# A change to a kernel

A Trainium2 kernel in Tile. Each change is traced through the code before it is run; then its result is given, and at the end why.

## The inputs

From the reference program:

~~~python
kernel_name = 'mk_perceiver_d2_seqx_r4_699a8a'
~~~

The reference program's inputs, by name, type and shape:

~~~text
x: float32 [16, 64, 256]
ctx_1024: float32 [16, 1024, 256]
fside_BxS2_0: float32 [16, 1024]
mask_BxS2_bf0: bool [16, 1024]
mask_BxS2_bk0: bool [16, 1024]
L0_xattn_Wq: float32 [256, 256]
L0_xattn_bq: float32 [256]
L0_xattn_Wkv: float32 [256, 512]
L0_xattn_bkv: float32 [512]
L0_xattn_Wout: float32 [256, 256]
L0_xattn_bout: float32 [256]
L0_attn_Wq: float32 [256, 256]
L0_attn_bq: float32 [256]
L0_attn_Wk: float32 [256, 256]
L0_attn_bk: float32 [256]
L0_attn_Wv: float32 [256, 256]
L0_attn_bv: float32 [256]
L0_ffn_w_router: float32 [256, 8]
L0_ffn_w1: float32 [8, 256, 1024]
L0_ffn_w2: float32 [8, 1024, 256]
L0_ffn_bias: float32 [1, 1, 256]
L1_xattn_Wq_w: float32 [256, 256]
L1_xattn_Wq_b: float32 [256]
L1_xattn_Wkv_w: float32 [512, 256]
L1_xattn_Wkv_b: float32 [512]
L1_xattn_out_w: float32 [256, 256]
L1_xattn_out_b: float32 [256]
L1_attn_w_qkv: float32 [256, 768]
L1_attn_w_proj: float32 [256, 256]
L1_attn_b_proj: float32 [256]
L1_ffn_w_gate: float32 [704, 256]
L1_ffn_w_up: float32 [704, 256]
L1_ffn_w_down: float32 [256, 704]
~~~

## The kernel

This version passes the check below. Parts that the changes do not touch are left out, as marked.

~~~python
from contextlib import ExitStack, contextmanager
import numpy as np
import concourse.bass as bass
import concourse.tile as tile
from concourse import mybir
from concourse._compat import with_exitstack
F32 = mybir.dt.float32
I32 = mybir.dt.int32
U32 = mybir.dt.uint32
U8 = mybir.dt.uint8
AF = mybir.ActivationFunctionType
ALU = mybir.AluOpType
AX = mybir.AxisListType
PSUM = bass.MemoryType.PSUM
DRAM = bass.MemoryType.DRAM
P = 128
B, SQ, SK, D = 16, 64, 1024, 256
H, HD = 16, 16
T = B * SQ
NT = T // P
KC = D // P
E, CAP, FF = 8, 256, 1024
NI = 704
BLK = 16
EPS = 1e-5
BIG = 1e30
_CONSTS = {}
# ... lines 28 to 48 left out
NCONST = _n
COLB = ("L0_xattn_bq", "L0_xattn_bk", "L0_xattn_bv", "L0_attn_bq", "L0_attn_bk", "L1_xattn_bq", "L1_xattn_bk", "L1_xattn_bv")
ROWB = ("L0_xattn_bout", "L0_attn_bv", "L0_ffn_bias", "L1_xattn_out_b", "L1_attn_b_proj")
def _constants():
    c = np.zeros((P, NCONST), np.float32)
    def put(name, value):
        a, b = _CONSTS[name]
        c[:, a:b] = value
# ... lines 57 to 95 left out
def kernel_body(ctx: ExitStack, tc: tile.TileContext, a: dict, out: bass.AP):
    nc = tc.nc
    cpool = ctx.enter_context(tc.tile_pool(name="cpool", bufs=1))
    xpool = ctx.enter_context(tc.tile_pool(name="xpool", bufs=1))
    small = ctx.enter_context(tc.tile_pool(name="small", bufs=3))
    dram = ctx.enter_context(tc.tile_pool(name="dram", bufs=1, space=DRAM))
    psum = {}
    @contextmanager
    def banks(own, lent=0):
        with ExitStack() as st:
            psum["w"] = st.enter_context(tc.tile_pool(name="ps_w", bufs=8 - own - lent, space=PSUM))
            if own:
                psum["o"] = st.enter_context(tc.tile_pool(name="ps_o", bufs=own, space=PSUM))
            yield
    def bank():
        return psum["w"].tile([P, 512], F32, name="psw")
    consts = cpool.tile([P, NCONST], F32, name="consts")
    nc.gpsimd.dma_start(consts, a["consts"])
    def const(name):
        lo, hi = _CONSTS[name]
        return consts[:, lo:hi]
    ident = const("ident")
    eps = const("eps")
    xf = a["x"].rearrange("b s d -> (b s) d")
    of = out.rearrange("b s d -> (b s) d")
    x = [xpool.tile([P, D], F32, name=f"x_{n}") for n in range(NT)]
    colb = cpool.tile([P, KC * len(COLB)], F32, name="colb")
    rowb = cpool.tile([P, D * len(ROWB)], F32, name="rowb")
    def colbias(name, dt):
        j = KC * COLB.index(name) + dt
        return colb[:, j : j + 1]
    def rowbias(name):
        j = D * ROWB.index(name)
        return rowb[:, j : j + D]
    first_layer = ExitStack()
    wpool = first_layer.enter_context(tc.tile_pool(name="wpool", bufs=1))
    def weight(name, cols, eng, pool=cpool):
        w = pool.tile([P, KC, cols], F32, name=f"w_{name}")
        eng.dma_start(w, a[name].rearrange("(c p) n -> p c n", p=P))
        return w
    w0kv = weight("L0_xattn_Wkv", 2 * D, nc.scalar, wpool)
    nc.scalar.dma_start(colb, a["colb"])
    nc.scalar.dma_start(x[0], xf[:P, :])
    w0q = weight("L0_xattn_Wq", D, nc.scalar, wpool)
    for n in range(1, NT):
        nc.scalar.dma_start(x[n], xf[n * P : (n + 1) * P, :])
    w0o = weight("L0_xattn_Wout", D, nc.scalar, wpool)
    nc.scalar.dma_start(rowb, a["rowb"].partition_broadcast(P))
    later = []
    def later_weight(name, cols, pool=cpool):
        w = pool.tile([P, KC, cols], F32, name=f"w_{name}")
        later.append((w, name))
        return w
    wa = [later_weight(f"L0_attn_{s}", D, wpool) for s in ("Wq", "Wk", "Wv")]
    wr = later_weight("L0_ffn_w_router", E, wpool)
    w1q = later_weight("L1_xattn_Wq_w", D)
    w1kv = later_weight("L1_xattn_Wkv_w", 2 * D)
# ... lines 153 to 155 left out
    turn = [0]
    def evacuate(dst, src, vector=None):
        turn[0] += 1
        if turn[0] % 2 if vector is None else vector:
            nc.vector.tensor_copy(dst, src)
        else:
            nc.scalar.copy(dst, src)
    def layernorm(pool):
        mv = small.tile([P, NT, 2], F32, name="mv")
        for n in range(NT):
            st = small.tile([P, 6], F32, name="bnst")
            nc.vector.bn_stats(st, x[n])
            nc.vector.bn_aggr(mv[:, n, :], st)
        sd = small.tile([P, NT], F32, name="sd")
        nc.scalar.activation(sd, mv[:, :, 1], AF.Sqrt, bias=eps)
        rstd = small.tile([P, NT], F32, name="rstd")
        nc.vector.reciprocal(rstd, sd)
        xn = pool.tile([P, NT, D], F32, name="xn")
        for n in range(NT):
            nc.vector.tensor_scalar(
                xn[:, n, :], x[n], mv[:, n, 0:1], rstd[:, n : n + 1], ALU.subtract, ALU.mult
            )
        return xn
    def layernorm_rows(pool, n):
        st = small.tile([P, 6], F32, name="bnst")
        nc.vector.bn_stats(st, x[n])
        mv = small.tile([P, 2], F32, name="mvr")
        nc.vector.bn_aggr(mv, st)
        va = small.tile([P, 1], F32, name="var")
        nc.vector.tensor_scalar(va, mv[:, 1:2], EPS, None, ALU.add)
        half = small.tile([P, 1], I32, name="half")
        nc.vector.tensor_scalar(half, va.bitcast(I32), 1, None, ALU.logical_shift_right)
        r = small.tile([P, 1], F32, name="rsd")
        nc.vector.tensor_scalar(r.bitcast(I32), half, -1.0, 1597463007.0, ALU.mult, ALU.add)
        t = small.tile([P, 1], F32, name="nwt")
        for _ in range(3):
            nc.gpsimd.tensor_scalar(t, r, va, r, ALU.mult, ALU.mult)
            nc.gpsimd.tensor_scalar(t, t, -0.5, 1.5, ALU.mult, ALU.add)
            nc.gpsimd.tensor_tensor(r, r, t, ALU.mult)
        xn = pool.tile([P, D], F32, name="xnr")
        nc.vector.tensor_scalar(xn, x[n], mv[:, 0:1], r, ALU.subtract, ALU.mult)
        return xn
    def transposed_rows(pool, xn, vector=None):
        pt = bank()
        for c in range(KC):
            nc.tensor.transpose(pt[:, c * P : (c + 1) * P], xn[:, c * P : (c + 1) * P], ident)
        xT = pool.tile([P, KC, P], F32, name="xTr")
        evacuate(xT, pt[:, : 2 * P].rearrange("p (c t) -> p c t", c=KC), vector)
        return xT
    def transposed(pool, xn, name, regroup=False):
        xT = pool.tile([P, KC, T], F32, name=name)
        for n in range(0, NT, 2):
            pt = bank()
            for c in range(KC):
                for j in range(2):
                    nc.tensor.transpose(
                        pt[:, (2 * c + j) * P : (2 * c + j + 1) * P],
                        xn[:, n + j, c * P : (c + 1) * P],
                        ident,
                    )
            if regroup:
                for c in range(KC):
                    evacuate(
                        xT[:, c, :].rearrange("p (s b) -> p b s", b=B)[:, 2 * n : 2 * n + 4, :],
                        pt[:, c * 256 : (c + 1) * 256].rearrange("p (b s) -> p b s", s=SQ),
                    )
            else:
                evacuate(xT[:, :, n * P : (n + 2) * P], pt.rearrange("p (c t) -> p c t", c=KC))
        return xT
    def project_rows(n, oT, w, bias):
        pm = bank()
        for c in range(KC):
            nc.tensor.matmul(pm[:, :D], oT[:, c, :], w[:, c, :], start=(c == 0), stop=(c == KC - 1))
        t = small.tile([P, D], F32, name="prow")
        nc.vector.tensor_tensor(t, pm[:, :D], bias, ALU.add)
        nc.gpsimd.tensor_tensor(x[n], x[n], t, ALU.add)
    def cross_attention(layer, wq, wkv, wo, bq, bk, bv, bo, mask, keep, bias, after, ready):
        with ExitStack() as st:
            two = st.enter_context(tc.tile_pool(name=f"xa2_{layer}", bufs=2))
            ctxT, negb, kT, v, qm = {}, {}, {}, {}, {}
            NP = H // 2
            NK = SK // P
            def load(b):
                if b in ready:
                    kT[b] = two.tile([P, KC, SK], F32, name="kT")
                    nc.sync.dma_start(kT[b], ready[b][0])
                    v[b] = two.tile([P, NK, D], F32, name="v")
                    nc.sync.dma_start(v[b], ready[b][1])
                else:
                    ctxT[b] = two.tile([P, KC, SK], F32, name="ctxT")
                    nc.sync.dma_start(ctxT[b], a["ctxT"][b].rearrange("(c p) k -> p c k", p=P))
                m8 = two.tile([P, SK], U8, name="m8")
                nc.sync.dma_start(m8, a[mask][b].partition_broadcast(P))
                nb = two.tile([P, SK], F32, name="negb")
                if keep:
                    nc.gpsimd.tensor_scalar(nb, m8, -BIG, BIG, ALU.mult, ALU.add)
                else:
                    nc.gpsimd.tensor_scalar(nb, m8, BIG, 0.0, ALU.mult, ALU.add)
                if bias is not None:
                    for h in range(2):
                        cols = slice(h * 512, (h + 1) * 512)
                        ab = two.tile([P, 512], F32, name="ab")
                        nc.sync.dma_start(ab, a[bias][b, cols].partition_broadcast(P))
                        nc.gpsimd.tensor_tensor(nb[:, cols], nb[:, cols], ab, ALU.subtract)
                negb[b] = nb
            def project(b, step, vector=None):
                if step == 0:
                    kT[b] = two.tile([P, KC, SK], F32, name="kT")
                    v[b] = two.tile([P, NK, D], F32, name="v")
# ... lines 265 to 279 left out
                else:
                    k = 2 * (step - 4)
                    for j in range(2):
                        for c in range(KC):
# ... lines 284 to 289 left out
                            )
                    evacuate(v[b][:, k : k + 2, :], pm.rearrange("p (k d) -> p k d", k=2), vector)
            def queries(n):
                xn = layernorm_rows(two, n)
                yield
                yield
                xT = transposed_rows(two, xn)
                yield
                pm = bank()
                for dt in range(KC):
                    for c in range(KC):
                        nc.tensor.matmul(
                            pm[:, dt * P : (dt + 1) * P],
                            wq[:, c, dt * P : (dt + 1) * P],
                            xT[:, c, :],
                            start=(c == 0),
                            stop=(c == KC - 1),
                        )
                qm[n] = two.tile([P, KC, 2, 2, SQ], F32, name="qm")
                for dt in range(KC):
                    for j in range(2):
                        nc.vector.tensor_scalar(
                            qm[n][:, dt, :, j, :],
                            pm[:, dt * P : (dt + 1) * P].rearrange("p (b q) -> p b q", q=SQ),
                            colbias(bq, dt),
                            const("parq")[:, j : j + 1],
                            ALU.add,
                            ALU.mult,
                        )
            wide = st.enter_context(tc.tile_pool(name=f"xa3_{layer}", bufs=8))
            turned = st.enter_context(tc.tile_pool(name=f"xa4_{layer}", bufs=8))
            slots = [(b, dt, hf) for b in range(B) for dt in range(KC) for hf in range(2)]
            mn, sums, es, eT, po, osb = {}, {}, {}, {}, {}, {}
            NG = 4
            def scores(b, dt, hf):
                if dt == 0 and hf == 0:
                    mn[b] = two.tile([P, 2, NP], F32, name="mn")
                    sums[b] = two.tile([P, NP], F32, name="sums")
                if hf == 0:
                    for g in range(NG):
                        es[b, dt, g] = wide.tile([P, SK], F32, name="e")
# ... lines 331 to 358 left out
            def transpose_keys(b, dt, k, vector):
                pt = bank()
                for g in range(NG):
                    nc.tensor.transpose(
                        pt[:, g * P : (g + 1) * P], es[b, dt, g][:, k * P : (k + 1) * P], ident
                    )
                eT[b, dt, k] = turned.tile([P, NG, P], F32, name="eT")
                evacuate(eT[b, dt, k], pt.rearrange("p (g q) -> p g q", g=NG), vector)
            def attend(b, dt, k):
                if dt == 0 and k == 0:
                    po[b] = psum["o"].tile([P, KC, P], F32, name="pso")
                e = eT.pop((b, dt, k))
                for g in range(NG):
                    pr = dt * NG + g
                    nc.tensor.matmul(
                        po[b][32 * g : 32 * g + 32, dt, :],
                        v[b][:, k, pr * 32 : (pr + 1) * 32],
                        e[:, g, :],
# ... lines 377 to 379 left out
            def outputs(b):
                n, half = b // 2, b % 2
                ot = two.tile([P, KC, P], F32, name="ot")
                evacuate(ot, po.pop(b))
                yield
                rec = two.tile([P, NP], F32, name="rec")
                nc.vector.reciprocal(rec, sums[b])
                if half == 0:
                    osb[n] = two.tile([P, NP, 2, HD], F32, name="osb")
                pq = bank()
                for c in range(KC):
                    nc.tensor.transpose(pq[:, c * P : (c + 1) * P], ot[:, c, :], ident)
                pov = pq[:, :D].rearrange("p (r j d) -> p r j d", j=2, d=HD)
                for j in range(2):
                    nc.vector.tensor_tensor(
                        osb[n][half * SQ : (half + 1) * SQ, :, j, :],
                        pov[j * SQ : (j + 1) * SQ, :, j, :],
                        rec[j * SQ : (j + 1) * SQ, :].unsqueeze(2).to_broadcast([SQ, NP, HD]),
                        ALU.mult,
                    )
                if half == 0:
                    return
                yield
                pt = bank()
                rows = osb[n].rearrange("p r j d -> p (r j d)")
                for c in range(KC):
                    nc.tensor.transpose(pt[:, c * P : (c + 1) * P], rows[:, c * P : (c + 1) * P], ident)
                oT = two.tile([P, KC, P], F32, name="oT")
                for c in range(KC):
                    nc.vector.tensor_scalar(
                        oT[:, c, :], pt[:, c * P : (c + 1) * P], colbias(bv, c), None, ALU.add
                    )
                yield
                project_rows(n, oT, wo, rowbias(bo))
            steps = [None if b in ready else (b, step) for b in range(B) for step in range(NP)][NP:]
            chains = []
            def advance():
                for o in list(chains):
                    if next(o, o) is o:
                        chains.remove(o)
            def end(b):
                yield from outputs(b)
                if b % 2 == 1:
                    yield from after(b // 2, two)
            load(0)
            with tc.manual_schedule(engines={mybir.EngineType.PE}):
                chains.append(queries(0))
                if 0 not in ready:
                    project(0, 0)
                    advance()
                    project(0, 1)
                while chains:
                    advance()
                load(1)
                scores(*slots[0])
# ... lines 435 to 438 left out
                for i in range(len(slots) + 1):
                    vector = i % 2 == 1
                    if i + 2 < len(slots):
                        scores(*slots[i + 2])
                    for part in range(2):
                        step = steps.pop(0) if steps else None
                        if step:
                            project(*step, vector)
                        if i < len(slots):
                            b, dt, hf = slots[i]
                            for k in (4 * hf + 2 * part, 4 * hf + 2 * part + 1):
                                transpose_keys(b, dt, k, vector)
                        advance()
                    if i > 0:
                        b, dt, hf = slots[i - 1]
                        for k in range(4 * hf, 4 * hf + 4):
                            attend(b, dt, k)
                        if dt == KC - 1 and hf == 1:
                            chains.append(end(b))
                            next(chains[-1])
                    if i % 4 == 0 and i // 4 + 2 < B:
                        load(i // 4 + 2)
                        if i == 4:
# ... lines 462 to 469 left out
    def finish_rows(n, oT):
        pt = bank()
        for c in range(KC):
            nc.tensor.transpose(pt[:, c * P : (c + 1) * P], oT[:, c, n * P : (n + 1) * P], ident)
        nc.vector.tensor_tensor(x[n], pt[:, :D], x[n], ALU.add)
    def make_ahead(b, pool):
        ctx_b = pool.tile([P, KC, SK], F32, name="actx")
        nc.sync.dma_start(ctx_b, a["ctxT"][b].rearrange("(c p) k -> p c k", p=P))
        kd = dram.tile([P, KC, SK], F32, name=f"kd{b}")
        vd = dram.tile([P, SK // P, D], F32, name=f"vd{b}")
        for dt in range(KC):
            ks = pool.tile([P, 2 * 512], F32, name="astage")
            for hf in range(2):
                cols = slice(hf * 512, (hf + 1) * 512)
                pm = psum["f"].tile([P, 512], F32, name="psf")
# ... lines 485 to 497 left out
        for k in range(0, SK // P, 4):
            vs = pool.tile([P, 2 * 512], F32, name="astage")
            for i in range(2):
                pm = psum["f"].tile([P, 512], F32, name="psf")
# ... lines 502 to 514 left out
    def rotated(pool, xT, w, b, dt, cols, rot, cos, sin, L):
# ... lines 516 to 520 left out
        y = pool.tile([P, 512], F32, name="y")
# ... lines 522 to 528 left out
        yc = pool.tile([P, 512], F32, name="yc")
# ... lines 530 to 535 left out
        ys = pool.tile([P, 512], F32, name="ys")
# ... lines 537 to 543 left out
    def column_attention(wq, wk, wv, bq, bk, bv, rot, cos, sin):
        with ExitStack() as st:
            one = st.enter_context(tc.tile_pool(name="ca1", bufs=1))
            with tc.tile_pool(name="ca0", bufs=1) as first:
                xT = transposed(one, layernorm(first), "xT", True)
            two = st.enter_context(tc.tile_pool(name="ca2", bufs=2, reuse_waits="tile"))
            kz = one.tile([P, KC, SQ, 2, B], F32, name="kz")
            qT = one.tile([P, KC, T], F32, name="qT")
            vz = one.tile([P, SQ // 4, H // 2, 2, HD], F32, name="vz")
            oT = one.tile([P, KC, T], F32, name="oT")
            bz = one.tile([P, H // 2, 2, HD], F32, name="bz")
# ... lines 555 to 564 left out
            x2 = one.tile([P, KC, SQ, 2, B], F32, name="x2")
# ... lines 566 to 572 left out
            NG = 4
            NQ = 8
            def project(dt, hf):
                cols = slice(hf * 512, (hf + 1) * 512)
                yc, ys = rotated(two, xT, wk, bk, dt, cols, rot, cos, sin, B)
                nc.vector.tensor_tensor(yc, yc, ys, ALU.add)
                y3 = yc.rearrange("p (s l) -> p s l", l=B)
                seqs = slice(hf * 32, (hf + 1) * 32)
                nc.gpsimd.tensor_scalar(kz[:, dt, seqs, 0, :], y3, const("parq")[:, 0:1], 1.0, ALU.mult, ALU.mult)
                nc.scalar.activation(kz[:, dt, seqs, 1, :], y3, AF.Copy, scale=const("parq")[:, 1:2])
                yc, ys = rotated(two, xT, wq, bq, dt, cols, rot, cos, sin, B)
                nc.vector.tensor_tensor(qT[:, dt, cols], yc, ys, ALU.add)
# ... lines 585 to 607 left out
            def weights(hf):
# ... lines 609 to 623 left out
                W = NG * 256
                NB = W // B
                e = two.tile([P, W], F32, name="e")
# ... lines 627 to 631 left out
                mn = two.tile([P, NB], F32, name="mn")
# ... lines 633 to 635 left out
                sums = two.tile([P, NB], F32, name="sums")
# ... lines 637 to 640 left out
                eT = two.tile([P, NG, KC, NQ, B], F32, name="eT")
# ... lines 642 to 674 left out
    def fp4(pool, dst, src, rows, n, tag, most=None):
        nb = n // BLK
        most = most or n
        shape = [rows, nb, BLK]
        av = pool.tile([P, most], F32, name=f"av{tag}")[:rows, :n]
        a3 = av.rearrange("p (g k) -> p g k", k=BLK)
        nc.scalar.activation(av, src, AF.Abs)
        scl = pool.tile([P, most // BLK], F32, name=f"scl{tag}")[:rows, :nb]
        nc.vector.tensor_reduce(scl, a3, AX.X, ALU.max)
        nc.vector.tensor_scalar(scl, scl, 1.0 / 6.0, 1e-12, ALU.mult, ALU.max)
        rsc = pool.tile([P, most // BLK], F32, name=f"rsc{tag}")[:rows, :nb]
        nc.vector.reciprocal(rsc, scl)
        nc.vector.tensor_tensor(a3, a3, rsc.unsqueeze(2).to_broadcast(shape), ALU.mult)
        hi = pool.tile([P, most], F32, name=f"hi{tag}")[:rows, :n]
        nc.vector.tensor_scalar(hi, av, 5.0, 2.0, ALU.is_gt, ALU.mult)
        nc.vector.scalar_tensor_tensor(hi, av, 3.5, hi, ALU.is_gt, ALU.add)
        nc.vector.scalar_tensor_tensor(hi, av, 2.5, hi, ALU.is_gt, ALU.add)
        lo = pool.tile([P, most], F32, name=f"lo{tag}")[:rows, :n]
        nc.vector.tensor_scalar(lo, av, 1.75, None, ALU.is_gt)
        for mid in (1.25, 0.75, 0.25):
            nc.vector.scalar_tensor_tensor(lo, av, mid, lo, ALU.is_gt, ALU.add)
        nc.vector.scalar_tensor_tensor(lo, hi, 2.0, lo, ALU.mult, ALU.add)
        nc.vector.scalar_tensor_tensor(
            hi.rearrange("p (g k) -> p g k", k=BLK),
            lo.rearrange("p (g k) -> p g k", k=BLK),
            0.5,
            scl.unsqueeze(2).to_broadcast(shape),
            ALU.mult,
            ALU.mult,
        )
        nc.vector.scalar_tensor_tensor(
            dst.bitcast(I32), src.bitcast(I32), -0x80000000, hi.bitcast(I32), ALU.bitwise_and, ALU.bitwise_or
        )
    def moe(between):
        with ExitStack() as st:
            one = st.enter_context(tc.tile_pool(name="moe1", bufs=1))
            two = st.enter_context(tc.tile_pool(name="moe2", bufs=2))
            four = st.enter_context(tc.tile_pool(name="moe4", bufs=4))
            xn = layernorm(one)
            xT = transposed(one, xn, "xT")
            S3 = [P, NT, E]
            lg = bank()[:, : NT * E]
# ... lines 717 to 725 left out
            def tiny(name, shape=(P, NT), dtype=F32):
                return one.tile(list(shape), dtype, name=name)
            def wide8(t):
                return t.unsqueeze(2).to_broadcast(S3)
# ... lines 730 to 799 left out
            for e in range(E):
# ... lines 801 to 805 left out
                xe = two.tile([P, 2, D], F32, name="xe")
# ... lines 807 to 813 left out
                xeT = two.tile([P, KC, CAP], F32, name="xeT")
                evacuate(xeT, pt.rearrange("p (c t) -> p c t", c=KC))
                hT = two.tile([P, FF // P, CAP], F32, name="hT")
# ... lines 817 to 830 left out
                ye = two.tile([P, 2, D], F32, name="ye")
# ... lines 832 to 844 left out
            for n in range(NT):
                nc.gpsimd.tensor_tensor(x[n], x[n], rowbias("L0_ffn_bias"), ALU.add)
                for k in range(2):
                    g = four.tile([P, D], F32, name="g")
# ... lines 849 to 859 left out
    xb = dram.tile([E * CAP, D], F32, name="xb")
    yb = dram.tile([E * CAP, D], F32, name="yb")
    zero = wpool.tile([P, 4 * D], F32, name="zero")
# ... lines 863 to 869 left out
    def load_expert(e):
        w1 = ewpool[0].tile([P, KC, FF], F32, name="w1")
        nc.sync.dma_start(w1, a["L0_ffn_w1"][e].rearrange("(c p) f -> p c f", p=P))
        w2 = ewpool[0].tile([P, FF // P, D], F32, name="w2")
        nc.sync.dma_start(w2, a["L0_ffn_w2"][e].rearrange("(f p) d -> p f d", p=P))
        ew[e] = (w1, w2)
    RG = 8
    PG = NI // RG
    NCH = (NI + P - 1) // P
    wgT = cpool.tile([P, KC, NI], F32, name="wgT")
    wuT = cpool.tile([P, KC, NI], F32, name="wuT")
    wdT = cpool.tile([P, NCH, D], F32, name="wdT")
    def quantize_weights(step, pool):
        if step < 4:
# ... lines 884 to 886 left out
            raw = pool.tile([P, n], F32, name="qraw")[:PG]
            nc.sync.dma_start(
                raw, a[name].rearrange("(p r) k -> p r k", r=RG)[:, r0 : r0 + 4, :]
            )
            q = pool.tile([P, n], F32, name="qres")[:PG]
            fp4(pool, q, raw, PG, n, "w")
            for c in range(KC):
                pt = bank()
                for j in range(4):
                    nc.tensor.transpose(
                        pt[:, j * P : j * P + PG], q[:, j * D + c * P : j * D + (c + 1) * P], ident[:PG, :PG]
                    )
                evacuate(
                    dst[:, c, :].rearrange("p (g r) -> p r g", r=RG)[:, r0 : r0 + 4, :],
                    pt.rearrange("p (r g) -> p r g", r=4)[:, :, :PG],
                )
        elif step < 6:
            t = step - 4
            raw = pool.tile([P, 4 * D], F32, name="qraw")[:, :NI]
            nc.sync.dma_start(raw, a["L1_ffn_w_down"][t * P : (t + 1) * P, :])
            q = pool.tile([P, 4 * D], F32, name="qres")[:, :NI]
            fp4(pool, q, raw, P, NI, "d")
            for g in range(0, NCH, 3):
                pt = bank()
                for j in range(3):
                    w = min(P, NI - (g + j) * P)
                    nc.tensor.transpose(
                        pt[:w, j * P : (j + 1) * P], q[:, (g + j) * P : (g + j) * P + w], ident
                    )
                for j in range(3):
                    w = min(P, NI - (g + j) * P)
                    evacuate(wdT[:w, g + j, t * P : (t + 1) * P], pt[:w, j * P : (j + 1) * P])
    def last_layers(one):
        NG = 4
        wq, wk, wv = (wqkv[:, :, i * D : (i + 1) * D] for i in range(3))
        rot, cos, sin = const("rot1"), const("cos1"), const("sin1")
        onz = const("onz")
        vzs = [one.tile([P, H // 2, 3, HD], F32, name=f"vz{i}") for i in range(2)]
        for vz in vzs:
            nc.gpsimd.memset(vz, 0.0)
        NH = NI // 2
        def row_attention(n, two):
            vz = vzs[n % 2]
            xn = layernorm_rows(two, n)
            yield
            yield
            xT = transposed_rows(two, xn)
            yield
            pm = bank()
            for i, (w, dt) in enumerate((w, dt) for w in (wq, wk) for dt in range(KC)):
                for c in range(KC):
                    nc.tensor.matmul(
                        pm[:, i * P : (i + 1) * P],
                        w[:, c, dt * P : (dt + 1) * P],
                        xT[:, c, :],
                        start=(c == 0),
                        stop=(c == KC - 1),
                    )
            yy = one.tile([P, 2, 512], F32, name="ra")
            y, yc = yy[:, 0, :], yy[:, 1, :]
            nc.scalar.copy(y, pm)
            shape = [P, 8, SQ]
            nc.gpsimd.tensor_tensor(
                yc.rearrange("p (s l) -> p s l", l=SQ),
                y.rearrange("p (s l) -> p s l", l=SQ),
                cos.unsqueeze(1).to_broadcast(shape),
                ALU.mult,
            )
            yield
            pr = bank()
            nc.tensor.matmul(pr, rot, y, start=True, stop=True)
            nc.vector.tensor_tensor(
                y.rearrange("p (s l) -> p s l", l=SQ),
                pr.rearrange("p (s l) -> p s l", l=SQ),
                sin.unsqueeze(1).to_broadcast(shape),
                ALU.mult,
            )
            kT = one.tile([P, KC, P], F32, name="rkT")
            nc.vector.tensor_tensor(kT.rearrange("p c t -> p (c t)"), yc[:, 256:], y[:, 256:], ALU.add)
            nc.vector.tensor_tensor(yc[:, :256], yc[:, :256], y[:, :256], ALU.add)
            qm = one.tile([P, KC, 2, 2, SQ], F32, name="rqm")
            for j in range(2):
                nc.gpsimd.tensor_scalar(
                    qm[:, :, :, j, :],
                    yc[:, :256].rearrange("p (c s l) -> p c s l", c=KC, l=SQ),
                    const("parq")[:, j : j + 1],
                    1.0,
                    ALU.mult,
                    ALU.mult,
                )
            yield
            pm = bank()
            for c in range(KC):
                nc.tensor.matmul(pm[:, :D], xT[:, c, :], wv[:, c, :], start=(c == 0), stop=(c == KC - 1))
            pv = pm[:, :D].rearrange("p (r j d) -> p r j d", j=2, d=HD)
            for j in range(2):
                nc.scalar.copy(vz[:, :, 2 * j, :], pv[:, :, j, :])
            yield
            sc = [bank() for _ in range(NG)]
            for dt in range(KC):
                for i in range(2):
# ... lines 988 to 997 left out
            e = one.tile([P, NG, 4, SQ], F32, name="ra")
            for g in range(NG):
                s3 = sc[g][:, :256].rearrange("p (s l) -> p s l", l=SQ)
                mn = two.tile([P, 4], F32, name="rmn")
                nc.vector.tensor_reduce(mn, s3, AX.X, ALU.min)
                nc.vector.tensor_tensor(
                    e[:, g, :, :], s3, mn.unsqueeze(2).to_broadcast([P, 4, SQ]), ALU.subtract
                )
            e2 = e.rearrange("p g s l -> p (g s l)")
            nc.scalar.activation(e2, e2, AF.Exp, scale=-1.0)
            yield
            eT = one.tile([P, KC, NG, P], F32, name="turned")
            for dt in range(KC):
                pt = bank()
                for g in range(NG):
# ... lines 1013 to 1015 left out
                        ident,
                    )
                evacuate(eT[:, dt, :, :], pt.rearrange("p (g q) -> p g q", g=NG), False)
            yield
            po = [bank() for _ in range(2)]
            for dt in range(KC):
                for j in range(2):
                    for g in range(NG):
                        for i in range(2):
                            r = slice(i * SQ, (i + 1) * SQ)
                            nc.tensor.matmul(
                                po[i][32 * g : 32 * g + 32, dt * SQ : (dt + 1) * SQ],
                                vz[r, dt * NG + g, j : j + 2, :].rearrange("p z d -> p (z d)"),
                                eT[r, dt, g, j * SQ : (j + 1) * SQ],
# ... lines 1030 to 1043 left out
            oT = two.tile([P, KC, P], F32, name="oT")
            for i in range(2):
                rec = two.tile([P, P], F32, name="rrec")
                nc.vector.reciprocal(rec, po[i][:, P : 2 * P])
                nc.vector.tensor_tensor(
                    oT[:, :, i * SQ : (i + 1) * SQ],
                    po[i][:, :P].rearrange("p (t q) -> p t q", q=SQ),
                    rec.rearrange("p (t q) -> p t q", q=SQ),
                    ALU.mult,
                )
            yield
            project_rows(n, oT, wproj, rowbias("L1_attn_b_proj"))
            yield
        def feed_forward(n, two):
            tok = slice(n * P, (n + 1) * P)
            xn = layernorm_rows(two, n)
            xq = two.tile([P, D], F32, name="xnr")
            fp4(one, xq, xn, P, D, "h", NI)
            for _ in range(4):
                yield
            xT = transposed_rows(two, xq)
            yield
            h = one.tile([P, NI], F32, name="h")
            for g in range(2):
                cols = slice(g * NH, (g + 1) * NH)
                pg = bank()[:, :NH]
                pu = bank()[:, :NH]
                for ps, w in ((pg, wgT), (pu, wuT)):
                    for c in range(KC):
                        nc.tensor.matmul(
                            ps, xT[:, c, :], w[:, c, cols], start=(c == 0), stop=(c == KC - 1)
                        )
                nc.scalar.activation(h[:, cols], pg, AF.Silu)
                nc.vector.tensor_tensor(h[:, cols], pu, h[:, cols], ALU.mult)
                yield
            for g in range(2):
                cols = slice(g * NH, (g + 1) * NH)
                fp4(one, h[:, cols], h[:, cols], P, NH, "h", NI)
                yield
            yield
            hT = one.tile([P, 8, P], F32, name="turned")
            for g in range(0, NCH, 3):
                pt = bank()
                for j in range(3):
                    w = min(P, NI - (g + j) * P)
                    nc.tensor.transpose(
                        pt[:w, j * P : (j + 1) * P], h[:, (g + j) * P : (g + j) * P + w], ident
                    )
                if g + 3 < NCH:
                    evacuate(hT[:, g : g + 3, :], pt[:, : 3 * P].rearrange("p (j t) -> p j t", j=3), False)
                else:
                    evacuate(hT[:, g : g + 2, :], pt[:, : 2 * P].rearrange("p (j t) -> p j t", j=2), False)
                    w = NI - (g + 2) * P
                    evacuate(hT[:w, g + 2, :], pt[:w, 2 * P : 3 * P], False)
            yield
            py = bank()[:, :D]
            for j in range(NCH):
                w = min(P, NI - j * P)
                nc.tensor.matmul(py, hT[:w, j, :], wdT[:w, j, :], start=(j == 0), stop=(j == NCH - 1))
            y = two.tile([P, D], F32, name="xnr")
            nc.vector.tensor_tensor(y, py, x[n], ALU.add)
            nc.sync.dma_start(of[tok, :], y)
        def chain(n, two):
            yield from row_attention(n, two)
            yield from feed_forward(n, two)
        return chain
    def nothing(n, two):
        return iter(())
    AHEAD = 8
    ready = {}
    with first_layer:
# ... lines 1115 to 1119 left out
        with (
            tc.tile_pool(name="ahead", bufs=2) as ahead,
            tc.tile_pool(name="ps_f", bufs=2, space=PSUM) as psum["f"],
        ):
# ... lines 1124 to 1128 left out
            with (
                tc.tile_pool(name="ew", bufs=2) as pool,
                banks(0, 2),
                tc.tile_pool(name="qw", bufs=1) as qpool,
# ... lines 1133 to 1139 left out
    with banks(1), tc.tile_pool(name="ll1", bufs=1) as one:
# ... lines 1141 to 1146 left out
    def col(v):
        return v.reshape(KC, P).T
    bias = {
        "L0_xattn_bq": i["L0_xattn_bq"],
        "L0_xattn_bk": i["L0_xattn_bkv"][:D],
        "L0_xattn_bv": i["L0_xattn_bkv"][D:],
        "L0_attn_bq": i["L0_attn_bq"],
        "L0_attn_bk": i["L0_attn_bk"],
# ... lines 1155 to 1179 left out
def kernel(**inputs):
# ... lines 1181 to 1184 left out
    for name, v in _layout(inputs).items():
        arrays[f"in_{name}_dram"] = v
        args[name] = nc.dram_tensor(f"in_{name}_dram", v.shape, mybir.dt.from_np(v.dtype), kind="ExternalInput").ap()
    out = nc.dram_tensor("out_0_dram", (B, SQ, D), F32, kind="ExternalOutput").ap()
# ... lines 1189 to 1193 left out
~~~

## The check

Each version is built for the chip and then run in the instruction-level simulator with its race detector on. The run must end, and the outputs must be finite and agree with the reference within bounds. A version can fail by a data race, a semaphore race, a deadlock, NaN or inf, wrong values, a read of memory that it has not written, or a refusal by the build. The simulator fills memory that was never written with NaN and refuses most reads of bytes that still belong to an earlier tile. Tile gives a tile its slot at its first write; tiles of one tag take their slots in the order in which the code first writes them, while other ready work may be reordered; a deadlock over slots is found when the kernel is built.

## Change 1, to the kernel above

~~~diff
--- before.py
+++ after.py
@@ -193,7 +193,10 @@
             nc.gpsimd.tensor_scalar(t, t, -0.5, 1.5, ALU.mult, ALU.add)
             nc.gpsimd.tensor_tensor(r, r, t, ALU.mult)
         xn = pool.tile([P, D], F32, name="xnr")
-        nc.vector.tensor_scalar(xn, x[n], mv[:, 0:1], r, ALU.subtract, ALU.mult)
+        nc.gpsimd.tensor_scalar(xn, x[n], mv[:, 0:1], r, ALU.subtract, ALU.mult)
+        yield
+        yield
+        yield
         return xn
     def transposed_rows(pool, xn, vector=None):
         pt = bank()
@@ -235,6 +238,12 @@
             ctxT, negb, kT, v, qm = {}, {}, {}, {}, {}
             NP = H // 2
             NK = SK // P
+            bqm = st.enter_context(tc.tile_pool(name=f"xa1_{layer}", bufs=1)).tile([P, 2, KC], F32, name="bqm")
+            for j in range(2):
+                lo = KC * COLB.index(bq)
+                nc.vector.tensor_scalar(
+                    bqm[:, j, :], colb[:, lo : lo + KC], const("parq")[:, j : j + 1], None, ALU.mult
+                )
             def load(b):
                 if b in ready:
                     kT[b] = two.tile([P, KC, SK], F32, name="kT")
@@ -290,10 +299,9 @@
                             )
                     evacuate(v[b][:, k : k + 2, :], pm.rearrange("p (k d) -> p k d", k=2), vector)
             def queries(n):
-                xn = layernorm_rows(two, n)
+                xn = yield from layernorm_rows(two, n)
+                xT = transposed_rows(two, xn, False)
                 yield
-                yield
-                xT = transposed_rows(two, xn)
                 yield
                 pm = bank()
                 for dt in range(KC):
@@ -308,13 +316,12 @@
                 qm[n] = two.tile([P, KC, 2, 2, SQ], F32, name="qm")
                 for dt in range(KC):
                     for j in range(2):
-                        nc.vector.tensor_scalar(
+                        nc.scalar.activation(
                             qm[n][:, dt, :, j, :],
                             pm[:, dt * P : (dt + 1) * P].rearrange("p (b q) -> p b q", q=SQ),
-                            colbias(bq, dt),
-                            const("parq")[:, j : j + 1],
-                            ALU.add,
-                            ALU.mult,
+                            AF.Identity,
+                            scale=const("parq")[:, j : j + 1],
+                            bias=bqm[:, j, dt : dt + 1],
                         )
             wide = st.enter_context(tc.tile_pool(name=f"xa3_{layer}", bufs=8))
             turned = st.enter_context(tc.tile_pool(name=f"xa4_{layer}", bufs=8))
@@ -380,7 +387,8 @@
             def outputs(b):
                 n, half = b // 2, b % 2
                 ot = two.tile([P, KC, P], F32, name="ot")
-                evacuate(ot, po.pop(b))
+                evacuate(ot, po.pop(b), False)
+                yield
                 yield
                 rec = two.tile([P, NP], F32, name="rec")
                 nc.vector.reciprocal(rec, sums[b])
@@ -400,6 +408,7 @@
                 if half == 0:
                     return
                 yield
+                yield
                 pt = bank()
                 rows = osb[n].rearrange("p r j d -> p (r j d)")
                 for c in range(KC):
@@ -409,6 +418,7 @@
                     nc.vector.tensor_scalar(
                         oT[:, c, :], pt[:, c * P : (c + 1) * P], colbias(bv, c), None, ALU.add
                     )
+                yield
                 yield
                 project_rows(n, oT, wo, rowbias(bo))
             steps = [None if b in ready else (b, step) for b in range(B) for step in range(NP)][NP:]
@@ -420,6 +430,8 @@
             def end(b):
                 yield from outputs(b)
                 if b % 2 == 1:
+                    for _ in range(2):
+                        yield
                     yield from after(b // 2, two)
             load(0)
             with tc.manual_schedule(engines={mybir.EngineType.PE}):
@@ -447,8 +459,8 @@
                         if i < len(slots):
                             b, dt, hf = slots[i]
                             for k in (4 * hf + 2 * part, 4 * hf + 2 * part + 1):
-                                transpose_keys(b, dt, k, vector)
-                        advance()
+                                transpose_keys(b, dt, k, vector and (layer == 0 or part == 0))
+                                advance()
                     if i > 0:
                         b, dt, hf = slots[i - 1]
                         for k in range(4 * hf, 4 * hf + 4):
@@ -679,20 +691,24 @@
         av = pool.tile([P, most], F32, name=f"av{tag}")[:rows, :n]
         a3 = av.rearrange("p (g k) -> p g k", k=BLK)
         nc.scalar.activation(av, src, AF.Abs)
+        yield
         scl = pool.tile([P, most // BLK], F32, name=f"scl{tag}")[:rows, :nb]
         nc.vector.tensor_reduce(scl, a3, AX.X, ALU.max)
         nc.vector.tensor_scalar(scl, scl, 1.0 / 6.0, 1e-12, ALU.mult, ALU.max)
         rsc = pool.tile([P, most // BLK], F32, name=f"rsc{tag}")[:rows, :nb]
         nc.vector.reciprocal(rsc, scl)
         nc.vector.tensor_tensor(a3, a3, rsc.unsqueeze(2).to_broadcast(shape), ALU.mult)
+        yield
         hi = pool.tile([P, most], F32, name=f"hi{tag}")[:rows, :n]
         nc.vector.tensor_scalar(hi, av, 5.0, 2.0, ALU.is_gt, ALU.mult)
         nc.vector.scalar_tensor_tensor(hi, av, 3.5, hi, ALU.is_gt, ALU.add)
         nc.vector.scalar_tensor_tensor(hi, av, 2.5, hi, ALU.is_gt, ALU.add)
+        yield
         lo = pool.tile([P, most], F32, name=f"lo{tag}")[:rows, :n]
         nc.vector.tensor_scalar(lo, av, 1.75, None, ALU.is_gt)
         for mid in (1.25, 0.75, 0.25):
             nc.vector.scalar_tensor_tensor(lo, av, mid, lo, ALU.is_gt, ALU.add)
+        yield
         nc.vector.scalar_tensor_tensor(lo, hi, 2.0, lo, ALU.mult, ALU.add)
         nc.vector.scalar_tensor_tensor(
             hi.rearrange("p (g k) -> p g k", k=BLK),
@@ -705,6 +721,7 @@
         nc.vector.scalar_tensor_tensor(
             dst.bitcast(I32), src.bitcast(I32), -0x80000000, hi.bitcast(I32), ALU.bitwise_and, ALU.bitwise_or
         )
+        yield
     def moe(between):
         with ExitStack() as st:
             one = st.enter_context(tc.tile_pool(name="moe1", bufs=1))
@@ -889,7 +906,8 @@
                 raw, a[name].rearrange("(p r) k -> p r k", r=RG)[:, r0 : r0 + 4, :]
             )
             q = pool.tile([P, n], F32, name="qres")[:PG]
-            fp4(pool, q, raw, PG, n, "w")
+            for _ in fp4(pool, q, raw, PG, n, "w"):
+                pass
             for c in range(KC):
                 pt = bank()
                 for j in range(4):
@@ -905,7 +923,8 @@
             raw = pool.tile([P, 4 * D], F32, name="qraw")[:, :NI]
             nc.sync.dma_start(raw, a["L1_ffn_w_down"][t * P : (t + 1) * P, :])
             q = pool.tile([P, 4 * D], F32, name="qres")[:, :NI]
-            fp4(pool, q, raw, P, NI, "d")
+            for _ in fp4(pool, q, raw, P, NI, "d"):
+                pass
             for g in range(0, NCH, 3):
                 pt = bank()
                 for j in range(3):
@@ -927,10 +946,9 @@
         NH = NI // 2
         def row_attention(n, two):
             vz = vzs[n % 2]
-            xn = layernorm_rows(two, n)
-            yield
-            yield
-            xT = transposed_rows(two, xn)
+            xn = yield from layernorm_rows(two, n)
+            xT = transposed_rows(two, xn, False)
+            yield
             yield
             pm = bank()
             for i, (w, dt) in enumerate((w, dt) for w in (wq, wk) for dt in range(KC)):
@@ -953,6 +971,7 @@
                 ALU.mult,
             )
             yield
+            yield
             pr = bank()
             nc.tensor.matmul(pr, rot, y, start=True, stop=True)
             nc.vector.tensor_tensor(
@@ -961,6 +980,7 @@
                 sin.unsqueeze(1).to_broadcast(shape),
                 ALU.mult,
             )
+            yield
             kT = one.tile([P, KC, P], F32, name="rkT")
             nc.vector.tensor_tensor(kT.rearrange("p c t -> p (c t)"), yc[:, 256:], y[:, 256:], ALU.add)
             nc.vector.tensor_tensor(yc[:, :256], yc[:, :256], y[:, :256], ALU.add)
@@ -981,6 +1001,7 @@
             pv = pm[:, :D].rearrange("p (r j d) -> p r j d", j=2, d=HD)
             for j in range(2):
                 nc.scalar.copy(vz[:, :, 2 * j, :], pv[:, :, j, :])
+            yield
             yield
             sc = [bank() for _ in range(NG)]
             for dt in range(KC):
@@ -1003,8 +1024,11 @@
                 nc.vector.tensor_tensor(
                     e[:, g, :, :], s3, mn.unsqueeze(2).to_broadcast([P, 4, SQ]), ALU.subtract
                 )
+                if g % 2 == 1:
+                    yield
             e2 = e.rearrange("p g s l -> p (g s l)")
             nc.scalar.activation(e2, e2, AF.Exp, scale=-1.0)
+            yield
             yield
             eT = one.tile([P, KC, NG, P], F32, name="turned")
             for dt in range(KC):
@@ -1016,6 +1040,7 @@
                         ident,
                     )
                 evacuate(eT[:, dt, :, :], pt.rearrange("p (g q) -> p g q", g=NG), False)
+            yield
             yield
             po = [bank() for _ in range(2)]
             for dt in range(KC):
@@ -1051,17 +1076,19 @@
                     rec.rearrange("p (t q) -> p t q", q=SQ),
                     ALU.mult,
                 )
+                yield
             yield
             project_rows(n, oT, wproj, rowbias("L1_attn_b_proj"))
+            yield
             yield
         def feed_forward(n, two):
             tok = slice(n * P, (n + 1) * P)
-            xn = layernorm_rows(two, n)
+            xn = yield from layernorm_rows(two, n)
             xq = two.tile([P, D], F32, name="xnr")
-            fp4(one, xq, xn, P, D, "h", NI)
-            for _ in range(4):
-                yield
-            xT = transposed_rows(two, xq)
+            yield from fp4(one, xq, xn, P, D, "h", NI)
+            yield
+            xT = transposed_rows(two, xq, False)
+            yield
             yield
             h = one.tile([P, NI], F32, name="h")
             for g in range(2):
@@ -1075,11 +1102,10 @@
                         )
                 nc.scalar.activation(h[:, cols], pg, AF.Silu)
                 nc.vector.tensor_tensor(h[:, cols], pu, h[:, cols], ALU.mult)
-                yield
+            yield
             for g in range(2):
                 cols = slice(g * NH, (g + 1) * NH)
-                fp4(one, h[:, cols], h[:, cols], P, NH, "h", NI)
-                yield
+                yield from fp4(one, h[:, cols], h[:, cols], P, NH, "h", NI)
             yield
             hT = one.tile([P, 8, P], F32, name="turned")
             for g in range(0, NCH, 3):
@@ -1095,6 +1121,7 @@
                     evacuate(hT[:, g : g + 2, :], pt[:, : 2 * P].rearrange("p (j t) -> p j t", j=2), False)
                     w = NI - (g + 2) * P
                     evacuate(hT[:w, g + 2, :], pt[:w, 2 * P : 3 * P], False)
+            yield
             yield
             py = bank()[:, :D]
             for j in range(NCH):
~~~

### Trace

1. The diff, hunk by hunk.
 - `layernorm_rows`: the last op moves to `nc.gpsimd`; it becomes a generator with three yields after `xn` (tag `xnr`) is written.
 - `cross_attention`: new pool `xa1_` with tile `bqm` [P,2,KC].
 - `queries`: `yield from`; evacuation on ScalarE; `qm` by `AF.Identity` with pointer scale and bias.
 - `outputs`, `end`: more yields; `ot` evacuated on ScalarE.
 - Main loop: `advance()` moves into the `for k` loop; the `vector` choice changes.
 - `fp4`: becomes a generator with five yields; `quantize_weights` drains it.
 - `row_attention`, `feed_forward`: more yields and ScalarE evacuations.

2. `bqm`. `colb` is filled by `nc.scalar.dma_start(colb, ...)` and `parq` sits in `consts`, both DMA'd earlier. Slice `colb[:, lo : lo + KC]` matches `bqm[:, j, :]`, two columns each. The old result is (pm + bq)·parq; the new one is parq·pm + parq·bq, the same up to rounding. The Trainium skill's ScalarE page gives func(scale·in + bias) with [128,1] pointers and lets ScalarE read PSUM. This closes.

3. GpSimd `tensor_scalar` in `layernorm_rows`. Operands `x[n]`, `mv`, `r` and `xn` are all SBUF, fp32, so the ban on GpSimd in PSUM is not met. `mv` and `r` are complete before the first yield, so the small tags (three slots) are not held across yields. The output is written to `xn` before the yields. This closes.

4. Generators without a driver? Every printed call of `fp4` and `layernorm_rows` now uses `yield from` or a `for _ in` loop. In `quantize_weights` `q` is fully traced before its transposes. This closes.

5. PSUM held across the new yields. The four `sc` banks are now read over two yields (after g=1 and g=3). `banks(1)` gives 8−1 = 7 work banks. The readers are VectorE reductions and subtractions, which need no later PE instruction, so PE can wait for them. `pm`, `pr` and `pt` are consumed in the segment that fills them. In `feed_forward` two `pg` and two `pu` are consumed by ScalarE and VectorE, also without PE. This closes.

6. Length of a layer 1 chain for odd b, numbering yields as printed.
 - `outputs`: 1,2 after `ot`; 3,4; 5,6 after `oT`. `end`: 7,8.
 - `row_attention`: 9–11 in the norm; 12,13 after `xT`; 14,15; 16; 17; 18,19; 20,21 in the `g` loop; 22,23; 24,25; 26,27; 28; 29,30.
 - `feed_forward`: 31–33 in the norm; 34–38 in `fp4`; 39; 40,41 after `xT`; 42; 43–52; 53; 54,55.
 So segment 56 holds `py`. Lines 988–997 and 1030–1043 are left out; no printed line puts a yield there.

7. Steady spacing. The advances per i are two parts times two k, so four. Odd b arrives every eight i, so chain n+1 trails chain n by 32 segments, and the older chain goes first in `for o in list(chains)`. Tag `turned`, one slot: chain n reads `hT` in segment 56 and chain n+1 fills `eT` in segment 24 of the same advance, later in code. The order closes there. Tag `xnr`, two slots: chain n+1 writes its attention `xn` in segment 9, with chain n in 41. Chain n read `xq` by transposes in 40, so both of its slots can be released by then. This closes for that pair.

8. The last trip. `slots` has 16·2·2 = 64 entries, and i runs 0 to 64. The new `advance()` lies under `if i < len(slots):`, so i = 64 advances nothing, where the old line advanced twice. Chain 6 (b=13) has last slot 55 and is appended at i = 56 with segment 1. Trips i = 57..63 give 7·4 = 28 advances, ending at segment 29. At i = 64 chain 7 (b=15) is appended and runs segment 1. The trailing distance is therefore 28, not 32.
 The drain of the remaining chains is in left-out lines 462–469; the printed `while chains: advance()` shows how `advance` treats two live chains: segment s of chain 7 follows segment s+28 of chain 6.

9. Does `xnr` survive a distance of 28? Both chains draw it from the same `two`, `bufs=2`.
 - Chain 6 segment 31: `feed_forward` writes `xn6`. It stays live until the last `fp4` op, which reads `src.bitcast(I32)`.
 - Chain 6 segment 37 (`lo` ops), then chain 7 segment 9: `xn7` is first written and takes the second slot.
 - Chain 6 segment 38: the last `fp4` op writes `dst`, the first write of `xq6`, while itself reading `xn6`. The `xn6` slot cannot be released before that op. `xq6` needs the slot of `xn7`.
 - `xn7` is released only after its transposes, chain 7 segment 12.
 - Chain 6 segment 40 transposes `xq6`; in that same advance chain 7 segment 12 comes after it.

10. Can the engine order break this cycle? `tc.manual_schedule(engines={mybir.EngineType.PE})` fixes PE in code order, so the transposes of `xq6` precede those of `xn7`. The cycle: transpose of `xq6` waits for `xq6`; `xq6` waits for the slot of `xn7`; that waits for the transposes of `xn7`, which stand behind the transpose of `xq6` on PE. First writes of one tag go in code order, so `xq6` cannot be given its slot ahead of `xn7`. Queries take no `xnr` tile at this point, since all eight row blocks are already queried, and chain 5 is finished. The suspicion is confirmed on the printed lines.

11. `turned` at distance 28. Chain 7 fills `eT` in segment 24 (chain 6 at 52) and reads it in 26. Chain 6 fills `hT` in 54, before that read in code. Its ScalarE evacuation waits for the `po` matmuls, but PE next needs `hT` only in segment 56, after them. Two `pt` and two `po` fit seven banks. This one closes.

12. Weighing. Arithmetic, operands and banks hold. The fault met is a slot cycle over `xnr` between the last two row chains, caused by the missing advances at i = 64. It follows from code order and does not depend on timing; it would be found when the kernel is built. The remaining doubt is the left-out drain and any unseen yield in `row_attention`. The forecast is a deadlock.

Verdict before the run: it deadlocks (chance of passing: 14 in 100).

### Result

The version deadlocked.

~~~text
DeadlockException: Deadlock detected!
Tile xnr_15101 (needed by I-15149, InstTensorScalarPtr from kernel.py::721) is waiting for a slot of tag 'xnr' (without tag= or offset=, a tile's tag is its name) of pool 'xa2_1' (bufs=2); all of that tag's slots are held by xnr_15086, xnr_15145.
If the tiles on a line above must be live at the same time, raise bufs= for their tag or give some of them another tag.
  line 1216, in kernel: with tile.TileContext(nc) as tc:
~~~

## Trying a fix

Steps 8 to 10 found it: `xnr_15101` is `xq6`, first written at line 721, `fp4`'s last op; `xnr_15086` is `xn6`, `xnr_15145` is `xn7`, filling both slots of `xa2_1`. The repair must restore trip 64's four advances, keeping chain 7 at distance 32.

~~~diff
--- before.py
+++ after.py
@@ -462,4 +462,7 @@
                                 transpose_keys(b, dt, k, vector and (layer == 0 or part == 0))
                                 advance()
+                        else:
+                            advance()
+                            advance()
                     if i > 0:
                         b, dt, hf = slots[i - 1]
~~~

With four advances at i = 64, chain 6 stands at segment 33 when chain 7 runs segment 1, the distance of every earlier pair. `xq6` is then transposed in segment 40, before `xn7` is first written beside segment 41. `turned` and the banks keep their steady order, and no tile is added. The left-out drain could still hold a fault that this one hid, as could the values, which have not been compared yet. Chance of passing: 84 in 100.

The patched version passed the check.

The run confirms that four advances at i = 64 cure the fault; no part of the change is given up. It does not show the patched version on a chip. "The repair must restore" is wrong twice: the kernel before the change advanced twice there, and `feed_forward` is another place to mend, by quantising `xn` in place as `h` is. The double need of `xnr` stays, and whether it deadlocks still depends on the spacing.

## Why change 1 failed

The check states the rule: a tile takes its slot at its first write, and tiles of one tag do so in code order. A tile that waits for a slot whose release stands behind its own reader in a fixed engine order never gets it. Before the change, `layernorm_rows` and `fp4` ran in one segment, so no other chain could draw `xnr` between `xn` and `xq`.

On a chip. The build stops while the instructions are being ordered, so no program exists and nothing reaches a chip.

The trace in hindsight. Steps 8 to 10 decided it, and they hold. Step 6 left open an unseen yield in lines 988–997 and 1030–1043, and step 8 left open the drain in 462–469. The reported deadlock supports the count of step 6: an unseen yield in those lines of `row_attention` would put the transposes of `xn7` ahead of those of `xq6` on PE, and the cycle would not close. Step 7 checked `xnr` without the tiles of `queries`, an omission that does not affect the drain. Step 5 left out `po`, whose second bank is now read after the new yield in the `oT` loop; its readers are on VectorE, so that step's conclusion stands. Its "read over two yields" is one too many: only the yield after g = 1 lies between reads of `sc`, and the one after g = 3 follows the last read. Step 11's closing of `turned` at distance 28 was not run: the first build stopped, and the patched version keeps the distance at 32.

To carry over. When yields are added to interleaved chains that share a tag under a fixed engine order, or the calls that advance them are moved, recount the segment distance for the last pair as well as the steady one, and count every tile of the tag each chain holds at once, including a destination first written while its source is still read.
